# A change to a kernel

A Trainium2 kernel in Tile for eight cores. Each change is traced through the code before it is run; then its result is given, and at the end why.

## The inputs

From the reference program:

~~~python
kernel_name = 'mk_vit_tower_d1_tok_img768_r4_71fe2c'
~~~

The reference program's inputs, by name, type and shape, before any split over the cores:

~~~text
x: bfloat16 [16, 3, 128, 128]
L0_tok_patch_w: bfloat16 [192, 3, 16, 16]
L0_tok_patch_b: bfloat16 [192]
L0_tok_ln_g: bfloat16 [192]
L0_tok_ln_b: bfloat16 [192]
L0_tok_qkv_w: bfloat16 [192, 576]
L0_tok_qkv_b: bfloat16 [576]
L0_tok_proj_w: bfloat16 [192, 192]
L0_tok_proj_b: bfloat16 [192]
L0_tok_ff1_w: bfloat16 [192, 768]
L0_tok_ff1_b: bfloat16 [768]
L0_tok_ff2_w: bfloat16 [768, 192]
L0_tok_ff2_b: bfloat16 [192]
L0_attn_w_in: bfloat16 [576, 192]
L0_attn_w_out: bfloat16 [192, 192]
L0_ffn_w_fc: bfloat16 [768, 192]
L0_ffn_b_fc: bfloat16 [768]
L0_ffn_w_proj: bfloat16 [192, 768]
L0_ffn_b_proj: bfloat16 [192]
L0_ffn_alpha_e: bfloat16 [3]
L0_ffn_alpha_r: bfloat16 [3]
~~~

## The kernel

This version passes the check below.

~~~python
import numpy as np
from concourse import mybir
import concourse.bass as bass
F32 = mybir.dt.float32
BF = mybir.dt.bfloat16
F16 = mybir.dt.float16
I16 = mybir.dt.int16
ALU = mybir.AluOpType
ACT = mybir.ActivationFunctionType
AX = mybir.AxisListType
ET = mybir.EngineType
MAGIC = 12582912.0
O16 = 1536.0
D = 192
FF = 768
NLE = "natural_log_exp_and_others"
def input_shard_spec():
    return {"x": (("core_a", "core_b", "hbm"), None, None, None)}
def _tables():
    c = np.zeros((128, D + 6), np.float32)
    pos = np.arange(64, dtype=np.float32)[:, None]
    i = np.arange(D // 2, dtype=np.float32)[None, :]
    ang = pos / np.power(np.float32(10000.0), 2.0 * i / D)
    pe = np.zeros((64, D), np.float32)
    pe[:, 0::2] = np.sin(ang)
    pe[:, 1::2] = np.cos(ang)
    c[:64, :D] = pe
    c[64:, :D] = pe
    par = (np.arange(128) // 16) % 2
    o = D
    for q in range(2):
        m = (par == q).astype(np.float32)
        c[:, o + q] = m
        c[:, o + 2 + q] = -O16 * m
    c[:, o + 4] = 1e-5
    b = np.zeros((128, 32 + FF), np.float32)
    b[:64, 0:16] = 1.0
    b[64:, 16:32] = 1.0
    for j in range(3):
        for t in range(2):
            for p in range(2):
                u = 2 * j + t
                b[4 * j + 2 * t + p, 32 + u * 128 + p * 64 : 32 + u * 128 + p * 64 + 64] = -1.0
    m = np.zeros((64, D + FF), np.float32)
    h = np.arange(FF)
    e = np.arange(D)
    for base in (0, 32):
        for a, E in enumerate((96, 144, 192)):
            for k, R in enumerate((2, 3, 4)):
                r = base + a * 3 + k
                m[r, :D] = e < E
                m[r, D:] = h < R * E
    return c, b, m
def kernel(tc, ins, outs):
    nc = tc.nc
    with tc.manual_schedule(engines={ET.PE, ET.Activation, ET.DVE, ET.Pool}):
        _body(tc, nc, ins, outs[0])
def _body(tc, nc, ins, out):
    V, S, P, T, SY = nc.vector, nc.scalar, nc.gpsimd, nc.tensor, nc.sync
    cn, bn, mn = _tables()
    bfnp = mybir.dt.np(BF)
    itab = nc.inline_tensor(np.eye(128, dtype=np.float32).astype(bfnp), name="itab")
    ctab = nc.inline_tensor(cn, name="ctab")
    btab = nc.inline_tensor(bn.astype(bfnp), name="btab")
    mtab = nc.inline_tensor(mn.astype(bfnp), name="mtab")
    with (
        tc.sbuf_pool(name="w", bufs=1) as wp,
        tc.sbuf_pool(name="act", bufs=1) as ap,
        tc.psum_pool(name="psS", bufs=1) as psS,
        tc.psum_pool(name="psH", bufs=2) as psH,
        tc.psum_pool(name="psD", bufs=1) as psD,
        tc.psum_pool(name="psA", bufs=2) as psA,
    ):
        def sb(shape, dt, name):
            return ap.tile(list(shape), dt, name=name)
        def wt(shape, dt, name):
            return wp.tile(list(shape), dt, name=name)
        def pa(shape, dt=F32):
            return psA.tile(list(shape), dt, name="pa", tag="pa")
        def ph(shape=(128, 512), dt=F32):
            return psH.tile(list(shape), dt, name="hp", tag="hp")
        def pq(shape=(128, 3, 512), dt=F32):
            return psS.tile(list(shape), dt, name="sp", tag="sp")
        def ph2():
            ts = [ph(), ph()]
            return ts, (lambda u: ts[u // 3][:, (u % 3) * 128 : (u % 3) * 128 + 128])
        def flat(t_):
            return t_.rearrange("p a b -> p (a b)")
        def mm(o_, l, r, first, last=True):
            T.matmul(o_, lhsT=l, rhs=r, start=first, stop=last, skip_group_check=True)
        recvs = {}
        for k, n in (("c1", 4), ("c2", 1), ("c3", 1), ("c4", 2), ("c5", 2)):
            recvs[k] = sb([128, 32, n], F32, "recv_" + k)
        recv6 = sb([96, 8, 16], F32, "recv6")
        gath = sb([128, 2, 4, D], BF, "gath")
        idb = wt([128, 128], BF, "idb")
        S.dma_start(out=idb[:], in_=itab[:])
        S.preload_act_table_set(NLE)
        pw_nat = wt([96, 2, FF], BF, "pw_nat")
        pwin = ins["L0_tok_patch_w"].rearrange("(t p) c h w -> p t (c h w)", p=96)
        for t in range(2):
            SY.dma_start(out=pw_nat[:, t, :], in_=pwin[:, t, :])
        X = wt([96, 16, 128], BF, "X")
        xin = ins["x"].rearrange("b c (h p) w -> c p b h w", p=16)
        Xv = X[:].rearrange("(c p q) n w -> c p q n w", p=16, q=2)
        for k, (c, b, q) in enumerate([(c, b, q) for c in range(3) for b in range(2) for q in range(2)]):
            eng = P if k % 2 else (S if k in (0, 4) else SY)
            eng.dma_start(out=Xv[c, :, q, b * 8 : b * 8 + 8, 0:120], in_=xin[c, :, b, :, q * 8 : q * 8 + 120])
        rows = wt([1, 2048], BF, "rows")
        off = {}
        pos = 0
        def vec(pre, k):
            return ins["L0_" + pre + k][:].unsqueeze(0)
        def rowload(pre, k):
            nonlocal pos
            n = ins["L0_" + pre + k].shape[0]
            P.dma_start(out=rows[0:1, pos : pos + n], in_=vec(pre, k))
            off[k] = pos
            pos += n
        def row(k, a=0, n=None):
            return rows[0:1, off[k] + a : off[k] + a + n]
        def load(eng, src, shape, name, dt=BF):
            t_ = wt(shape, dt, name)
            eng.dma_start(out=t_[0 : src.shape[0]] if src.shape[0] != shape[0] else t_[:], in_=src)
            return t_
        def wsrc(key, pat, p):
            return ins[key].rearrange(pat, p=p)
        g_t = load(SY, ins["L0_tok_ln_g"][:].unsqueeze(0).to_broadcast([128, D]), [128, D], "g_t")
        lb_t = load(SY, ins["L0_tok_ln_b"][:].unsqueeze(0).to_broadcast([128, D]), [128, D], "lb_t")
        ct = load(SY, ctab[:], [128, cn.shape[1]], "ct", F32)
        ff1w = load(SY, wsrc("L0_tok_ff1_w", "(t p) f -> p t f", 96), [97, 2, FF], "ff1w")
        ff2w = load(SY, wsrc("L0_tok_ff2_w", "(t p) f -> p t f", 128), [128, 6, D], "ff2w")
        qkvw = load(SY, wsrc("L0_tok_qkv_w", "(t p) f -> p t f", 96), [97, 2, 3 * D], "qkvw")
        win = load(SY, wsrc("L0_attn_w_in", "(p t) f -> p t f", 96), [96, 6, D], "win")
        mt = load(SY, mtab[:], [64, mn.shape[1]], "mt")
        bt = load(SY, btab[:], [128, bn.shape[1]], "bt")
        wout = load(SY, wsrc("L0_attn_w_out", "(p t) f -> p t f", 96), [96, 2, D], "wout")
        projw = load(SY, wsrc("L0_tok_proj_w", "(t p) f -> p t f", 96), [97, 2, D], "projw")
        wfc = load(SY, wsrc("L0_ffn_w_fc", "(p t) f -> p t f", 128), [128, 6, D], "wfc")
        wpr = load(SY, wsrc("L0_ffn_w_proj", "(t p) f -> p t f", 96), [96, 2, FF], "wpr")
        rowload("tok_", "patch_b")
        P.dma_start(out=ff1w[96:97, 1, :], in_=vec("tok_", "ff1_b"))
        rowload("tok_", "ff2_b")
        P.dma_start(out=qkvw[96:97, 1, :], in_=vec("tok_", "qkv_b"))
        rowload("ffn_", "alpha_e")
        rowload("ffn_", "alpha_r")
        P.dma_start(out=projw[96:97, 1, :], in_=vec("tok_", "proj_b"))
        bfc = load(P, ins["L0_ffn_b_fc"].rearrange("(p t) -> p t", p=128), [128, 6], "bfc")
        rowload("ffn_", "b_proj")
        idf_t = wt([128, 128], F32, "idf")
        idf = idf_t[:]
        pe_t = ct[:, 0:D]
        o = D
        m01 = [ct[0:96, o + q : o + q + 1] for q in range(2)]
        mO = [ct[0:96, o + 2 + q : o + 3 + q] for q in range(2)]
        eps = ct[:, o + 4 : o + 5]
        oblk = bt[:, 0:32]
        dum = wt([128, 512], BF, "dum")
        V.memset(dum[:], 1.0)
        ones = wt([1, 128], BF, "ones")
        V.memset(ones[:], 1.0)
        vbd1 = sb([128, 2, D], BF, "vbd1")
        V.memset(vbd1[:], 0.0)
        vbd2 = sb([128, 2, D], BF, "vbd2")
        V.memset(vbd2[:], 0.0)
        cneg = wt([128, 128], F16, "cneg")
        V.memset(cneg[:], -O16)
        cneg_b = wt([128, 64], BF, "cneg_b")
        V.memset(cneg_b[:], -128.0)
        arow = wt([1, 64], F32, "arow")
        V.memset(arow[:], 0.0)
        one1 = wt([1, 1], F32, "one1")
        V.memset(one1[:], 1.0)
        ones64 = wt([64, 1], BF, "ones64")
        V.memset(ones64[:], 1.0)
        xt_tiles = {}
        for name in ("x0T", "yT", "c1T", "x1T", "zT", "z3T"):
            xt_tiles[name] = [sb([96, 128], BF, name + "0"), sb([97, 128], BF, name + "1")]
            if name != "zT":
                V.memset(xt_tiles[name][1][96:97, :], 1.0)
        nbig = wt([128, 1], F32, "nbig")
        V.memset(nbig[:], -1e30)
        mx = sb([128, 4], F32, "mx")
        V.memset(mx[:], 0.0)
        am4 = sb([128, 2], F32, "am4")
        V.memset(am4[:], 0.0)
        am5 = sb([128, 2], F32, "am5")
        V.memset(am5[:], 0.0)
        dps = psD.tile([128, 512], F32, name="dps")
        def warm(n, cols=512):
            for _ in range(n):
                T.matmul(dps[:, 0:cols], lhsT=dum[:, 0:128], rhs=dum[:, 0:cols], start=True, stop=True, skip_group_check=True)
        def copy_round(o_, src, scale, off_):
            S.activation(o_, src, ACT.Copy, bias=off_, scale=scale)
        def rstd_of(var, n, name):
            p = var.shape[0]
            ln_ = sb([p, n], F32, name + "_l")
            S.activation(ln_[:], var, ACT.Ln, bias=eps[0:p])
            rs = sb([p, n], F32, name + "_rs")
            S.activation(rs[:], ln_[:], ACT.Exp, scale=-0.5)
            return rs
        def ln_stats(src, name):
            st = sb([128, 6], F32, name + "_st")
            V.bn_stats(st[:], src)
            mv = sb([128, 2], F32, name + "_mv")
            V.bn_aggr(mv[:], st[:])
            return mv, rstd_of(mv[:, 1:2], 1, name)
        warm(6)
        pwT = wt([96, 8, D], BF, "pwT")
        pws = [wt([96, 8, 96], BF, f"pws{t}") for t in range(2)]
        pwv = pw_nat[:].rearrange("p t (m s) -> p t s m", s=8)
        V.tensor_copy(pws[0][:], pwv[:, 0])
        S.copy(pws[1][:], pwv[:, 1])
        xp = pq()[:, 0, 0:D]
        tps = [ph([96, 4, D], BF), ph([96, 2, D], BF), pa([96, 2, D], BF)]
        for s_ in range(8):
            tp, si = (tps[0], s_) if s_ < 4 else (tps[s_ // 2 - 1], s_ % 2)
            for t in range(2):
                T.transpose(tp[:, si, t * 96 : t * 96 + 96], pws[t][:, s_, :], idb[0:96, 0:96])
        V.tensor_copy(pwT[:, 0:4, :], tps[0][:])
        S.copy(pwT[:, 4:6, :], tps[1][:])
        V.tensor_copy(pwT[:, 6:8, :], tps[2][:])
        warm(2)
        for s_ in range(8):
            mm(xp, X[:, :, s_::16], pwT[:, s_, :], s_ == 0, False)
        mm(xp, ones[:], row("patch_b", 0, D), False)
        bpe = wt([128, D], F32, "bpe")
        V.tensor_tensor(bpe[:], lb_t[:], pe_t, ALU.add)
        mv, rs = ln_stats(xp, "ln1")
        S.preload_act_table(ACT.Gelu_apprx_tanh)
        xg = sb([128, D], F32, "xg")
        V.scalar_tensor_tensor(xg[:], xp, mv[:, 0:1], g_t[:], ALU.subtract, ALU.mult)
        x0b = sb([128, D], BF, "x0b")
        V.scalar_tensor_tensor(x0b[:], xg[:], rs[:], bpe[:], ALU.mult, ALU.add)
        def evac2(src, name, split=True):
            o_ = xt_tiles[name]
            V.tensor_copy(o_[0][:], src[0][:])
            (S.copy if split else V.tensor_copy)(o_[1][0:96, :], src[1][:])
            return o_
        def transpose_bf(src, name, split=True):
            tp = [pa([96, 128], BF) for t in range(2)]
            for t in range(2):
                T.transpose(tp[t][:], src[:, t * 96 : t * 96 + 96], idb[:])
            return evac2(tp, name, split)
        def ff_hidden(xT, w1, name):
            ts, at = ph2()
            hT = sb([128, 6, 128], BF, name)
            for f in range(6):
                fs = slice(f * 128, f * 128 + 128)
                for kk in range(2):
                    mm(at(f), w1[0 : 96 + kk, kk, fs], xT[kk][:], f % 3 == 0 and kk == 0, kk == 1)
            for i in range(2):
                S.activation(flat(hT[:, 3 * i : 3 * i + 3, :]), ts[i][:, 0:384], ACT.Gelu_apprx_tanh)
            return hT
        V.tensor_copy(idf, idb[:])
        warm(4)
        x0T = transpose_bf(x0b, "x0T", False)
        x0 = sb([128, D], F32, "x0")
        V.scalar_tensor_tensor(x0[:], xg[:], rs[:], bpe[:], ALU.mult, ALU.add)
        warm(1)
        h0 = ff_hidden(x0T, ff1w, "h0")
        warm(1)
        S.preload_act_table_set(NLE)
        cmx = ph
        def colmax(col, p, name):
            ps = cmx()[:, 0:128]
            T.transpose(ps[:, 0:p], col.to_broadcast([p, 128]), idf[0:p, 0:p])
            o_ = sb([128, 1], F32, name)
            jk = sb([128, p], F32, name + "_jk")
            V.tensor_scalar(jk[:], ps[:, 0:p], 1.0 / 127.0, 1e-8 / 127.0, ALU.mult, ALU.max, accum_out=o_[:])
            return o_
        ae = row("alpha_e", 0, 3).unsqueeze(2).to_broadcast([1, 3, 3])
        ar = row("alpha_r", 0, 3).unsqueeze(1).to_broadcast([1, 3, 3])
        wcol = [sb([96, 1], F32, f"wcol{i}") for i in range(2)]
        V.tensor_reduce(wcol[0][:], win[:], AX.XY, ALU.max, apply_absolute_value=True)
        for base in (0, 32):
            V.tensor_tensor(arow[:, base : base + 9].rearrange("p (a b) -> p a b", b=3), ae, ar, ALU.mult)
        yp = [pa([96, 128]) for t in range(2)]
        for t in range(2):
            mm(yp[t][:], row("ff2_b", t * 96, 96), ones[:], True, False)
        for f in range(6):
            for t in range(2):
                mm(yp[t][:], ff2w[:, f, t * 96 : t * 96 + 96], h0[:, f, :], False, f == 5)
        yT = evac2(yp, "yT")
        swi = colmax(wcol[0][:], 96, "swi")
        iwi = sb([128, 1], F32, "iwi")
        V.reciprocal(iwi[:], swi[:])
        wq = sb([96, 6, D], F16, "wq")
        P.tensor_scalar(wq[:], win[:], iwi[0:96], O16, ALU.mult, ALU.add)
        idh = wt([128, 128], F16, "idh")
        P.tensor_copy(idh[:], idb[:])
        sv = sb([128, 4], F32, "sv")
        V.memset(sv[:, 0:1], 1.0)
        V.tensor_copy(sv[:, 1:4], swi[:].to_broadcast([128, 3]))
        fl1 = sb([128, 4], F32, "fl1")
        V.reciprocal(fl1[:], sv[:])
        fk = sb([128, 1], F32, "fk")
        V.tensor_scalar(fk[:], fl1[:, 1:2], fl1[:, 2:3], 4e-8 / 127.0, ALU.mult, ALU.mult)
        V.tensor_scalar_mul(fl1[:], fl1[:], 1e-8 / 127.0)
        def headcols(w, t, par):
            return w[:, t, 2 * D : 3 * D].rearrange("p (h r d) -> p h r d", r=2, d=16)[:, :, par, :]
        def qkv_mms(xT, w, biased):
            qk = [ph([96, 2, 128]), ph([96, 2, 128])]
            vp = pa([128, 2, 96])
            kn = [96, 97 if biased else 96]
            for i in (1, 0):
                for t in range(2):
                    for kk in range(2):
                        mm(qk[i][:, t, :], w[0 : kn[kk], kk, i * D + t * 96 : i * D + t * 96 + 96], xT[kk][0 : kn[kk], :],
                           t == 0 and kk == 0, kk == 1)
            for par in range(2):
                for b in range(2):
                    for kk in range(2):
                        mm(vp[64 * par : 64 * par + 64, b, :], xT[kk][0 : kn[kk], b * 64 : b * 64 + 64],
                           headcols(w, kk, par)[0 : kn[kk]], b == 0 and kk == 0, kk == 1)
            return qk[0], qk[1], vp
        def scores(qT, kbd, init=None):
            sp = pq()
            for part in range(2):
                if part == 0 and init is None:
                    continue
                for j in range(3):
                    for t in range(2):
                        for b in range(2):
                            js = slice(32 * j, 32 * j + 32)
                            T.matmul(sp[64 * b : 64 * b + 64, j, t * 128 : t * 128 + 128],
                                     lhsT=init[js, 0:64] if part == 0 else qT[js, t, b * 64 : b * 64 + 64],
                                     rhs=kbd[js, t, b].rearrange("p r k -> p (r k)"),
                                     start=(t == 0 and (part == 0 or init is None)), stop=True, skip_group_check=True)
            return sp
        def av(cp, aT, vbd, first=True, last=True):
            for j in range(3):
                for t in range(2):
                    for b in range(2):
                        hp_ = 3 * t + j
                        T.matmul(cp[t][32 * j : 32 * j + 32, b * 64 : b * 64 + 64],
                                 lhsT=vbd[:, b, hp_ * 32 : hp_ * 32 + 32],
                                 rhs=aT(2 * j + t, b),
                                 start=(first and b == 0), stop=last, skip_group_check=True)
        def vview(t_, par):
            return t_[64 * par : 64 * par + 64].rearrange("p b (h r d) -> p b h r d", r=2, d=16)[:, :, :, par, :]
        qp, kp, vp = qkv_mms(yT, qkvw, True)
        acp = pa([64, 1])
        mm(acp[:], arow[:], one1[:], True)
        kb1 = sb([96, 2, 2, 2, 64], BF, "kb1")
        kb1v = kb1[:].rearrange("p t b r k -> p (t b) r k")
        kv4 = kp[:].rearrange("p t (b k) -> p (t b) k", b=2)
        qT1 = sb([96, 2, 128], BF, "qT1")
        S.copy(qT1[:], qp[:])
        for par in range(2):
            V.tensor_scalar(kb1v[:, :, par, :], kv4, m01[par], None, ALU.mult)
        for par in range(2):
            S.copy(vview(vbd1, par), vp[64 * par : 64 * par + 64].rearrange("p b (h d) -> p b h d", d=16))
        sp1 = scores(qT1, kb1)
        for j in range(3):
            for t in range(2):
                for b in range(2):
                    js = slice(32 * j, 32 * j + 32)
                    c0 = 256 + t * 128 + b * 64
                    mm(sp1[:, j, c0 : c0 + 64], kb1[js, t, b].rearrange("p r k -> p (r k)"), qT1[js, t, b * 64 : b * 64 + 64], False)
        acol = wt([64, 1], F32, "acol")
        V.tensor_copy(acol[:], acp[:])
        nm1 = sb([128, 12], BF, "nm1")
        for j in range(3):
            V.tensor_reduce(nm1[:, 4 * j : 4 * j + 4], sp1[:, j, 0:256].rearrange("p (u k) -> p u k", k=64), AX.X, ALU.max)
        wqT = wt([96, 2, 3 * D], BF, "wqT")
        def wq_half(kk):
            tp = ph([96, 6, 96], F16)
            for t in range(6):
                T.transpose(tp[:, t, :], wq[:, t, kk * 96 : kk * 96 + 96], idh[0:96, 0:96])
            copy_round(wqT[:, kk, :].rearrange("p (e t) -> p t e", t=6), tp[:], 1.0, -O16)
        wq_half(0)
        nmp = pa([12, 128], BF)
        T.transpose(nmp[:], nm1[:], idb[:])
        nmT = sb([12, 128], BF, "nmT")
        V.tensor_copy(nmT[:], nmp[:])
        warm(1)
        for u in range(6):
            j, t = u // 2, u % 2
            mm(sp1[:, j, 256 + t * 128 : 384 + t * 128], bt[0:12, 32 + u * 128 : 160 + u * 128], nmT[:], False)
        aT1 = sb([128, 6, 128], BF, "aT1")
        for i in range(3):
            S.activation(flat(aT1[:, 2 * i : 2 * i + 2, :]), sp1[:, i, 256:512], ACT.Exp, scale=0.25)
        ahi = wt([64, 1], BF, "ahi")
        V.tensor_copy(ahi[:], acol[:])
        V.tensor_reduce(wcol[1][:], wout[:], AX.XY, ALU.max, apply_absolute_value=True)
        V.tensor_tensor(acol[32:64], acol[32:64], ahi[32:64], ALU.subtract)
        mo = wt([64, FF], BF, "mo")
        V.tensor_scalar(mo[:], mt[:, D:], acol[:], None, ALU.mult)
        warm(1)
        dn1 = ph([96, 2, 128])
        for j in range(3):
            for t in range(2):
                mm(dn1[32 * j : 32 * j + 32, t, :], oblk, aT1[:, 2 * j + t, :], t == 0)
        cp1 = [pa([96, 128]) for t in range(2)]
        av(cp1, lambda u, b: aT1[:, u, b * 64 : b * 64 + 64], vbd1)
        rd1 = sb([96, 2, 128], F32, "rd1")
        S.activation(rd1[:], dn1[:], ACT.Ln)
        S.activation(rd1[:], rd1[:], ACT.Exp, scale=-1.0)
        S.preload_act_table(ACT.Gelu_apprx_tanh)
        w0m = wt([128, 6, D + 1], BF, "w0m")
        w1m = wt([96, 2, FF], BF, "w1m")
        mo6 = mo[:].rearrange("k (p t) -> k t p", t=6)
        def w0_mask(ps, g):
            for i in range(2):
                mm(ps[:, i * D : i * D + D], mo6[:, 2 * g + i, :], mt[:, 0:D], i == 0, True)
                mm(ps[:, 384 + i : 385 + i], mo6[:, 2 * g + i, :], ones64[:], False, True)
        def w0_mul(ps, g):
            gs = slice(2 * g, 2 * g + 2)
            V.tensor_tensor(w0m[:, gs, 0:D], wfc[:, gs, :], ps[:, 0:384].rearrange("p (a b) -> p a b", a=2), ALU.mult)
            V.tensor_tensor(w0m[:, gs, D], bfc[:, gs], ps[:, 384:386], ALU.mult)
        def w1_mask(ps, t, hh):
            mm(ps[0:96, 0:384], mt[:, t * 96 : t * 96 + 96], mo[:, hh * 384 : hh * 384 + 384], True)
        def w1_mul(ps, t, hh):
            hs = slice(hh * 384, hh * 384 + 384)
            V.tensor_tensor(w1m[:, t, hs], wpr[:, t, hs], ps[0:96, 0:384], ALU.mult)
        w0T = wt([97, 2, FF], BF, "w0T")
        def w0_T(tp, t):
            n = 96 + t
            for f in range(6):
                T.transpose(tp[0:n, f, :], w0m[:, f, t * 96 : t * 96 + n], idb[:])
            S.copy(w0T[0:n, t, :].rearrange("p (e t) -> p t e", t=6), tp[0:n])
        w1T = wt([128, 6, D], BF, "w1T")
        def w1_T(tp, g):
            for f3 in range(3):
                f = g * 3 + f3
                for t in range(2):
                    T.transpose(tp[:, f3, t * 96 : t * 96 + 96], w1m[:, t, f * 128 : f * 128 + 128], idb[0:96, 0:96])
            S.copy(w1T[:, g * 3 : g * 3 + 3, :], tp[:])
        ps3 = pq()
        for g in range(3):
            w0_mask(ps3[:, g], g)
        c1T = xt_tiles["c1T"]
        for t in range(2):
            V.tensor_tensor(c1T[t][0:96, :], cp1[t][:], rd1[:, t, :], ALU.mult)
        xt_ = [pa([96, 128]) for t in range(2)]
        for t in range(2):
            mm(xt_[t][:], idb[0:96, 0:96], x0T[t][0:96, :], True, False)
            for kk in range(2):
                mm(xt_[t][:], projw[0 : 96 + kk, kk, t * 96 : t * 96 + 96], c1T[kk][:], False, kk == 1)
        x1T = evac2(xt_, "x1T", split=False)
        warm(1)
        h1 = ff_hidden(x1T, ff1w, "h1")
        S.preload_act_table_set(NLE)
        x1p = pa([128, D])
        for kk in range(2):
            mm(x1p[:], c1T[kk][:], projw[0 : 96 + kk, kk, :], kk == 0, kk == 1)
        x1 = sb([128, D], F32, "x1")
        V.tensor_tensor(x1[:], x1p[:], x0[:], ALU.add)
        for g in range(3):
            w0_mul(ps3[:, g], g)
        x2p = pa([128, D])
        mm(x2p[:], ones[:], row("ff2_b", 0, D), True, False)
        for f in range(6):
            mm(x2p[:], h1[:, f, :], ff2w[:, f, :], False, f == 5)
        wq_half(1)
        x2 = sb([128, D], F32, "x2")
        V.tensor_tensor(x2[:], x2p[:], x1[:], ALU.add)
        swo = colmax(wcol[1][:], 96, "swo")
        b1s = wt([1, D], BF, "b1s")
        bufs = [r[:] for r in recvs.values()] + [recv6[:], gath[:]]
        with tc.collective(replica_groups=[list(range(8))], shared_outs=bufs, sems=8) as cc:
            sems = list(cc.sems)
            def quad(cols, dst):
                n = dst.shape[1]
                V.tensor_reduce(dst, cols.unsqueeze(2).to_broadcast([128, n, 32]), AX.X, ALU.max, apply_transpose=True)
            def send(q, key):
                rv, n = recvs[key], q.shape[1]
                sem = sems.pop(0)
                src = q[0::32].unsqueeze(1).to_broadcast([4, 128, n])
                inc = cc.remote_dma_broadcast_einops(rv[:].rearrange("p (r a) n -> p r a n", a=4), src,
                                                     remote_sem=sem, repeat="R a p n -> S p R a n")
                g_ = sb([128, n if key == "c1" else 1], F32, key + "_g")
                waited = []
                def recv(floor, cols=(0,)):
                    if not waited:
                        cc.wait_inc(sem, inc, acquire=[rv[:]])
                    waited.append(1)
                    for i in cols:
                        src = rv[:, :, i] if key == "c1" else rv[:].rearrange("p x n -> p (x n)")
                        jk = sb([128, src.shape[1]], F32, f"{key}_jk{i}")
                        V.tensor_scalar(jk[:], src, 1.0 / 127.0, floor[:, i : i + 1], ALU.mult, ALU.max, accum_out=g_[:, i : i + 1])
                    return g_
                return recv
            def inv(g_, key):
                iv = sb([128, g_.shape[1]], F32, key + "_iv")
                V.reciprocal(iv[:], g_[:])
                return g_, iv
            def i16(t_):
                v = t_.bitcast(I16)
                if len(v.shape) == 2:
                    return v.rearrange("p (d z) -> p d z", z=2)[:, :, 0]
                return v.rearrange("p n (d z) -> p n d z", z=2)[:, :, :, 0]
            mv2, rs2 = ln_stats(x2[:], "ln2")
            ps3 = pq()
            w1_mask(ps3[:, 0], 0, 0)
            w1_mask(ps3[:, 1], 1, 0)
            w1_mul(ps3[:, 0], 0, 0)
            warm(3)
            zb = sb([128, D], BF, "zb")
            V.tensor_scalar(zb[:], x2[:], mv2[:, 0:1], rs2[:], ALU.subtract, ALU.mult)
            zT = transpose_bf(zb, "zT")
            warm(1)
            z = sb([128, D], F32, "z")
            V.tensor_scalar(z[:], x2[:], mv2[:, 0:1], rs2[:], ALU.subtract, ALU.mult)
            V.tensor_reduce(mx[:, 0:1], z[:], AX.X, ALU.max, apply_absolute_value=True)
            qp, kp, vp = qkv_mms(zT, wqT, False)
            V.tensor_reduce(mx[0:96, 2:3], kp[:], AX.XY, ALU.max, apply_absolute_value=True)
            V.tensor_reduce(mx[0:96, 1:2], qp[:], AX.XY, ALU.max, apply_absolute_value=True)
            V.tensor_reduce(mx[:, 3:4], vp[:], AX.XY, ALU.max, apply_absolute_value=True)
            q1 = sb([128, 4], F32, "q1")
            quad(mx[:], q1[:])
            rcv = send(q1[:], "c1")
            iwo = sb([128, 1], F32, "iwo")
            V.reciprocal(iwo[:], swo[:])
            w1_mul(ps3[:, 1], 1, 0)
            wo = sb([96, 2, D], F16, "wo")
            copy_round(wo[:], wout[:], iwo[0:96], O16)
            woT = wt([96, 2, D], F16, "woT")
            tp = pa([96, 2, 2, 96], F16)
            for kk in range(2):
                for t in range(2):
                    T.transpose(tp[:, kk, t, :], wo[:, t, kk * 96 : kk * 96 + 96], idh[0:96, 0:96])
            copy_round(woT[:].rearrange("p k (e t) -> p k t e", t=2), tp[:], 1.0, -O16)
            warm(6)
            g1 = rcv(fl1, (1, 2))
            i1 = sb([128, 4], F32, "i1")
            V.reciprocal(i1[:, 1:3], g1[:, 1:3])
            tq = sb([96, 2, 128], F16, "tq")
            copy_round(tq[:], qp[:], i1[0:96, 1:2], O16)
            tk = sb([96, 2, 128], F16, "tk")
            V.tensor_scalar(tk[:], kp[:], i1[0:96, 2:3], O16, ALU.mult, ALU.add)
            kb2 = sb([96, 2, 2, 2, 64], F16, "kb2")
            kb2v = kb2[:].rearrange("p t b r k -> p (t b) r k")
            tkv = tk[:].rearrange("p t (b k) -> p (t b) k", b=2)
            for par in range(2):
                V.tensor_scalar(kb2v[:, :, par, :], tkv, -O16, m01[par], ALU.add, ALU.mult)
            warm(2)
            sp2 = scores(tq, kb2, init=cneg)
            rcv(fl1, (3, 0))
            i1b = sb([128, 4], F32, "i1b")
            V.reciprocal(i1b[:], g1[:])
            s4p = g1
            tv = sb([128, 2, 96], F16, "tv")
            copy_round(tv[:], vp[:], i1b[:, 3:4], O16)
            am = sb([128, 1], F32, "am")
            V.tensor_reduce(am[:], sp2[:, :, 0:256], AX.XY, ALU.max, apply_absolute_value=True)
            q2 = sb([128, 1], F32, "q2")
            quad(am[:], q2[:])
            rcv = send(q2[:], "c2")
            s4 = sb([128, 4], F32, "s4")
            V.tensor_tensor(s4[:], s4p[:], sv[:], ALU.mult)
            sqk = sb([128, 1], F32, "sqk")
            V.tensor_scalar(sqk[:], s4[:, 1:2], s4[:, 2:3], 0.25, ALU.mult, ALU.mult)
            fl2 = sb([128, 1], F32, "fl2")
            V.tensor_scalar(fl2[:], i1b[:, 1:2], i1b[:, 2:3], fk[:], ALU.mult, ALU.mult)
            fv = sb([128, 1], F32, "fv")
            V.tensor_scalar(fv[:], i1b[:, 3:4], fl1[:, 3:4], None, ALU.mult)
            for par in range(2):
                copy_round(vview(vbd2, par), tv[64 * par : 64 * par + 64].rearrange("p b (h d) -> p b h d", d=16), 1.0, -O16)
            w0_T(ph([97, 6, 128], BF), 0)
            warm(3)
            w0_T(ph([97, 6, 128], BF), 1)
            warm(4)
            nm2 = sb([128, 12], F32, "nm2")
            V.tensor_reduce(nm2[:].rearrange("p (j u) -> p j u", u=4), sp2[:, :, 0:256].rearrange("p j (u k) -> p j u k", k=64), AX.X, ALU.max, negate=True)
            g2, i2 = inv(rcv(fl2), "c2")
            cm = sb([128, 12], F32, "cm")
            V.tensor_scalar(cm[:], nm2[:], i2[:], MAGIC, ALU.mult, ALU.add)
            se = sb([128, 1], F32, "se")
            t2 = sb([128, 12, 64], F32, "t2")
            e2 = sb([128, 12, 64], F32, "e2")
            s2 = sb([128, 12], F32, "s2")
            for j in range(3):
                js = slice(4 * j, 4 * j + 4)
                V.scalar_tensor_tensor(t2[:, js, :], sp2[:, j, 0:256].rearrange("p (u k) -> p u k", k=64), i2[:],
                                       cm[:, js].unsqueeze(2).to_broadcast([128, 4, 64]), ALU.mult, ALU.add)
                if j == 0:
                    V.tensor_tensor(se[:], g2[:], sqk[:], ALU.mult)
                S.activation(e2[:, js, :], i16(t2[:, js, :]), ACT.Exp, scale=se[:])
            for j in range(3):
                js = slice(4 * j, 4 * j + 4)
                V.reduce_sum(s2[:, js], e2[:, js, :], axis=AX.X)
            am3 = sb([128, 1], F32, "am3")
            V.tensor_reduce(am3[:], s2[:], AX.X, ALU.min, negate=True)
            q3 = sb([128, 1], F32, "q3")
            quad(am3[:], q3[:])
            rcv = send(q3[:], "c3")
            r2 = sb([128, 12], F32, "r2")
            V.reciprocal(r2[:], s2[:])
            p2 = [sb([128, 4, 64], F16, f"p2{j}") for j in range(3)]
            warm(4)
            ps3 = pq()
            for t in range(2):
                w1_mask(ps3[:, t], t, 1)
            mm(ps3[0:1, 2, 0:D], mo[:, 0:1], mt[:, 0:D], True)
            cp2 = [pa([96, 128]) for t in range(2)]
            av(cp2, lambda u, b: cneg_b[:, 0:64], vbd2, True, False)
            pTs = [ph([128, 512], F16), ph([128, 512], F16)]
            pT = lambda u: pTs[u // 3][:, (u % 3) * 128 : (u % 3) * 128 + 128]
            for j in (2, 0, 1):
                js = slice(4 * j, 4 * j + 4)
                (P if j == 2 else V).tensor_tensor(p2[j][:], e2[:, js, :], r2[:, js].unsqueeze(2).to_broadcast([128, 4, 64]), ALU.mult)
            for j in range(3):
                for t in range(2):
                    T.transpose(pT(2 * j + t), flat(p2[j][:, 2 * t : 2 * t + 2, :]), idh[:])
            warm(1)
            g3 = rcv(nbig)
            i3 = sb([128, 1], F32, "i3")
            V.tensor_scalar_mul(i3[:], g3[:], -127.0 * 127.0)
            aT2 = [sb([128, 3, 128], BF, f"aT2{i}") for i in range(2)]
            copy_round(flat(aT2[0][:]), pTs[0][:, 0:384], i3[:], 128.0)
            V.tensor_scalar(flat(aT2[1][:]), pTs[1][:, 0:384], i3[:], 128.0, ALU.mult, ALU.add)
            av(cp2, lambda u, b: aT2[u // 3][:, u % 3, b * 64 : b * 64 + 64], vbd2, False, True)
            for t in range(2):
                V.tensor_reduce(am4[0:96, t : t + 1], cp2[t][:], AX.X, ALU.max, apply_absolute_value=True)
            q4 = sb([128, 2], F32, "q4")
            quad(am4[:], q4[:])
            rcv = send(q4[:], "c4")
            sa = sb([128, 1], F32, "sa")
            V.reciprocal(sa[:], i3[:])
            sav = sb([128, 1], F32, "sav")
            V.tensor_tensor(sav[:], sa[:], s4[:, 3:4], ALU.mult)
            fl4 = sb([128, 1], F32, "fl4")
            V.tensor_tensor(fl4[:], fv[:], i3[:], ALU.mult)
            yq = [ph([96, 128]) for t in range(2)]
            for t in range(2):
                for kk in range(2):
                    mm(yq[t][:], woT[:, kk, t * 96 : t * 96 + 96], cneg[0:96, :], kk == 0, False)
            warm(3)
            zh = sb([128, D], F16, "zh")
            V.tensor_scalar(zh[:], z[:], i1b[:, 0:1], O16, ALU.mult, ALU.add)
            g4, i4 = inv(rcv(fl4), "c4")
            cq = [sb([96, 128], F16, f"cq{t}") for t in range(2)]
            V.tensor_scalar(cq[0][:], cp2[0][:], i4[0:96], O16, ALU.mult, ALU.add)
            copy_round(cq[1][:], cp2[1][:], i4[0:96], O16)
            for kk in range(2):
                for t in range(2):
                    mm(yq[t][:], woT[:, kk, t * 96 : t * 96 + 96], cq[kk][:], False, kk == 1)
            scw = sb([128, 1], F32, "scw")
            V.scalar_tensor_tensor(scw[:], g4[:], sav[:], swo[:], ALU.mult, ALU.mult)
            fl5 = sb([128, 1], F32, "fl5")
            V.tensor_scalar(fl5[:], i4[:], fl4[:], iwo[:], ALU.mult, ALU.mult)
            for t in range(2):
                V.tensor_reduce(am5[0:96, t : t + 1], yq[t][:], AX.X, ALU.max, apply_absolute_value=True)
            q5 = sb([128, 2], F32, "q5")
            quad(am5[:], q5[:])
            rcv = send(q5[:], "c5")
            zs = sb([96, 2, 128], F32, "zs")
            ztp = pa([96, 2, 128], F16)
            for t in range(2):
                T.transpose(ztp[:, t, :], zh[:, t * 96 : t * 96 + 96], idh[:])
            w1_T(pa([128, 3, D], BF), 0)
            warm(4)
            V.tensor_scalar(zs[:], ztp[:], -O16, s4[0:96, 0:1], ALU.add, ALU.mult)
            w1_mul(ps3[:, 0], 0, 1)
            g5, i5 = inv(rcv(fl5), "c5")
            ty = [sb([96, 128], F32, f"ty{t}") for t in range(2)]
            sy = sb([128, 1], F32, "sy")
            V.tensor_tensor(sy[:], g5[:], scw[:], ALU.mult)
            V.tensor_scalar(ty[0][:], yq[0][:], i5[0:96], MAGIC, ALU.mult, ALU.add)
            copy_round(ty[1][:], yq[1][:], i5[0:96], MAGIC)
            r = sb([96, 2, 128], F32, "r")
            st6 = sb([96, 2, 8], F32, "st6")
            for t in range(2):
                V.scalar_tensor_tensor(r[:, t], i16(ty[t][:]), sy[0:96], zs[:, t], ALU.mult, ALU.add)
            for t in range(2):
                V.bn_stats(st6[:, t, 0:6], r[:, t, :])
            V.tensor_reduce(st6[:, :, 6], r[:], AX.X, ALU.max)
            V.tensor_reduce(st6[:, :, 7], r[:], AX.X, ALU.min, negate=True)
            sem = sems.pop(0)
            inc = cc.remote_dma_broadcast_einops(recv6[:], st6[:].rearrange("p t s -> p (t s)"), remote_sem=sem, repeat="R p f -> S p R f")
            w1_mul(ps3[:, 1], 1, 1)
            warm(4)
            cc.wait_inc(sem, inc, acquire=[recv6[:]])
            rv6 = recv6[:].rearrange("p r (t s) -> p r t s", s=8)
            mv6 = sb([96, 2, 2], F32, "mv6")
            for t in range(2):
                V.bn_aggr(mv6[:, t, :], rv6[:, :, t, 0:6])
            rs6 = rstd_of(mv6[:, :, 1], 2, "rs6")
            ext = sb([96, 2, 2], F32, "ext")
            V.tensor_reduce(ext[:], rv6[:, :, :, 6:8].rearrange("p r t s -> p t s r"), AX.X, ALU.max)
            dv = sb([96, 2, 2], F32, "dv")
            V.tensor_tensor(dv[:, :, 0], ext[:, :, 0], mv6[:, :, 0], ALU.subtract)
            V.tensor_tensor(dv[:, :, 1], ext[:, :, 1], mv6[:, :, 0], ALU.add)
            dd = sb([96, 2], F32, "dd")
            V.tensor_reduce(dd[:], dv[:], AX.X, ALU.max)
            dm = sb([96, 2], F32, "dm")
            V.tensor_tensor(dm[:], dd[:], rs6[:], ALU.mult)
            dx = sb([96, 1], F32, "dx")
            V.tensor_reduce(dx[:], dm[:], AX.X, ALU.max)
            rn = [sb([96, 128], F32, f"rn{t}") for t in range(2)]
            for t in range(2):
                (P if t else V).tensor_scalar(rn[t][:], r[:, t], mv6[:, t, 0:1], rs6[:, t : t + 1], ALU.subtract, ALU.mult)
            s6 = colmax(dx[:], 96, "s6")
            i6 = sb([128, 1], F32, "i6")
            V.reciprocal(i6[:], s6[:])
            q6 = sb([96, 2, 128], F16, "q6")
            for t in range(2):
                V.tensor_scalar(q6[:, t], rn[t][:], i6[0:96], O16, ALU.mult, ALU.add)
            so6 = sb([128, 1], F32, "so6")
            S.mul(so6[:], s6[:], -O16)
            x2o = sb([128, D], F32, "x2o")
            S.activation(x2o[:], x2[:], ACT.Identity, bias=so6[:])
            warm(2)
            qtp = pa([128, D], F16)
            for t in range(2):
                T.transpose(qtp[:, t * 96 : t * 96 + 96], q6[:, t, :], idh[0:96, 0:96])
            x3 = sb([128, D], F32, "x3")
            V.scalar_tensor_tensor(x3[:], qtp[:], s6[:], x2o[:], ALU.mult, ALU.add)
            w1_T(pa([128, 3, D], BF), 1)
            mv3, rs3 = ln_stats(x3[:], "ln3")
            S.preload_act_table(ACT.Gelu_apprx_tanh)
            z3 = sb([128, D], BF, "z3")
            V.tensor_tensor(b1s[:], ps3[0:1, 2, 0:D], row("b_proj", 0, D), ALU.mult)
            V.tensor_scalar(z3[:], x3[:], mv3[:, 0:1], rs3[:], ALU.subtract, ALU.mult)
            warm(4)
            z3T = transpose_bf(z3, "z3T", False)
            warm(1)
            h3 = ff_hidden(z3T, w0T, "h3")
            op = pa([128, D])
            mm(op[:], ones[:], b1s[:], True, False)
            for f in range(6):
                mm(op[:], h3[:, f, :], w1T[:, f, :], False, f == 5)
            ob = sb([128, D], BF, "ob")
            V.tensor_tensor(ob[:], op[:], x3[:], ALU.add)
            for b in range(2):
                sem = sems.pop(0)
                inc = cc.remote_dma_broadcast_einops(gath[:, b], ob[64 * b : 64 * b + 64, :], remote_sem=sem,
                                                     repeat="R (i j) f -> S (R i) j f", sizes={"j": 4})
                cc.wait_inc(sem, inc, acquire=[gath[:, b]])
        ov = out.rearrange("b s d -> (b s) d").rearrange("(r b i j) d -> r i b (j d)", r=8, b=2, j=4)
        for b in range(2):
            (SY if b else S).dma_start(out=ov[:, :, b], in_=gath[:, b].rearrange("p j d -> p (j d)"))
~~~

## The check

Each version is built for the chip and then run in the instruction-level simulator with its race detector on. The run must end, and the outputs must be finite and agree with the reference within bounds. A version can fail by a data race, a semaphore race, a deadlock, NaN or inf, wrong values, a read of memory that it has not written, or a refusal by the build. The simulator fills memory that was never written with NaN and refuses most reads of bytes that still belong to an earlier tile. Tile gives a tile its slot at its first write; tiles of one tag take their slots in the order in which the code first writes them, while other ready work may be reordered; a deadlock over slots is found when the kernel is built. The race detector takes semaphore waits and drains, with what follows from them, as order. Queue order serves between TensorE's matmuls and transposes, except in the row-tile case below; on another engine it does not order a compute instruction's write after an earlier compute instruction's read, whatever the distance. It also counts as data races, when nothing orders them, two engines on one PSUM bank and 32-partition quadrant, reads included; two matmuls from different row tiles of one tiling mode into one bank and quadrant; and two Pool instructions in which different Q7 cores both read or both write the same 16 partitions, the cores being counted from each operand's start partition. A wait on an engine's compute instruction covers its earlier compute instructions. Most reads of SBUF or PSUM bytes last written under another tensor's name are refused, padding included.

## Change 1, to the kernel above

~~~diff
--- before.py
+++ after.py
@@ -59,7 +59,6 @@
     V, S, P, T, SY = nc.vector, nc.scalar, nc.gpsimd, nc.tensor, nc.sync
     cn, bn, mn = _tables()
     bfnp = mybir.dt.np(BF)
-    itab = nc.inline_tensor(np.eye(128, dtype=np.float32).astype(bfnp), name="itab")
     ctab = nc.inline_tensor(cn, name="ctab")
     btab = nc.inline_tensor(bn.astype(bfnp), name="btab")
     mtab = nc.inline_tensor(mn.astype(bfnp), name="mtab")
@@ -93,19 +92,18 @@
             recvs[k] = sb([128, 32, n], F32, "recv_" + k)
         recv6 = sb([96, 8, 16], F32, "recv6")
         gath = sb([128, 2, 4, D], BF, "gath")
+        X = wt([96, 8, 128], BF, "X")
+        Xb = X[:].rearrange("(c b g) r w -> b c g (r w)", c=3, b=2)
+        for b in range(2):
+            (SY if b else P).dma_start(out=Xb[b], in_=ins["x"][b].rearrange("c (g r) w -> c g (r w)", r=8))
         idb = wt([128, 128], BF, "idb")
-        S.dma_start(out=idb[:], in_=itab[:])
         S.preload_act_table_set(NLE)
-        pw_nat = wt([96, 2, FF], BF, "pw_nat")
-        pwin = ins["L0_tok_patch_w"].rearrange("(t p) c h w -> p t (c h w)", p=96)
+        pwn = [wt([96, FF], BF, f"pwn{t}") for t in range(2)]
         for t in range(2):
-            SY.dma_start(out=pw_nat[:, t, :], in_=pwin[:, t, :])
-        X = wt([96, 16, 128], BF, "X")
-        xin = ins["x"].rearrange("b c (h p) w -> c p b h w", p=16)
-        Xv = X[:].rearrange("(c p q) n w -> c p q n w", p=16, q=2)
-        for k, (c, b, q) in enumerate([(c, b, q) for c in range(3) for b in range(2) for q in range(2)]):
-            eng = P if k % 2 else (S if k in (0, 4) else SY)
-            eng.dma_start(out=Xv[c, :, q, b * 8 : b * 8 + 8, 0:120], in_=xin[c, :, b, :, q * 8 : q * 8 + 120])
+            (S if t else SY).dma_start(out=pwn[t][:], in_=ins["L0_tok_patch_w"][t * 96 : t * 96 + 96].rearrange("p c h w -> p (c h w)"))
+        S.preload_act_table_set(NLE)
+        P.memset(idb[:], 1.0)
+        P.affine_select(idb[:], idb[:], [[-1, 128]], ALU.is_equal, 0.0, base=0, channel_multiplier=1)
         rows = wt([1, 2048], BF, "rows")
         off = {}
         pos = 0
@@ -205,24 +203,31 @@
             mv = sb([128, 2], F32, name + "_mv")
             V.bn_aggr(mv[:], st[:])
             return mv, rstd_of(mv[:, 1:2], 1, name)
-        warm(6)
-        pwT = wt([96, 8, D], BF, "pwT")
-        pws = [wt([96, 8, 96], BF, f"pws{t}") for t in range(2)]
-        pwv = pw_nat[:].rearrange("p t (m s) -> p t s m", s=8)
-        V.tensor_copy(pws[0][:], pwv[:, 0])
-        S.copy(pws[1][:], pwv[:, 1])
+        warm(3)
+        pwT = [wt([128, 6, 96], BF, f"pwT{t}") for t in range(2)]
+        XT = wt([128, 3, 2, 16, 8], BF, "XT")
         xp = pq()[:, 0, 0:D]
-        tps = [ph([96, 4, D], BF), ph([96, 2, D], BF), pa([96, 2, D], BF)]
-        for s_ in range(8):
-            tp, si = (tps[0], s_) if s_ < 4 else (tps[s_ // 2 - 1], s_ % 2)
-            for t in range(2):
-                T.transpose(tp[:, si, t * 96 : t * 96 + 96], pws[t][:, s_, :], idb[0:96, 0:96])
-        V.tensor_copy(pwT[:, 0:4, :], tps[0][:])
-        S.copy(pwT[:, 4:6, :], tps[1][:])
-        V.tensor_copy(pwT[:, 6:8, :], tps[2][:])
-        warm(2)
-        for s_ in range(8):
-            mm(xp, X[:, :, s_::16], pwT[:, s_, :], s_ == 0, False)
+        def pw_T(t):
+            tp = pa([128, 6, 96], BF)
+            for k in range(6):
+                T.transpose(tp[:, k, :], pwn[t][:, k * 128 : k * 128 + 128], idb[0:96, 0:96])
+            S.copy(pwT[t][:], tp[:])
+        Xw = X[:].rearrange("p r (w q) -> p w r q", q=16)
+        Xp = []
+        for i, (w0, nw, f) in enumerate(((0, 4, V.tensor_copy), (4, 2, S.copy), (6, 2, V.tensor_copy))):
+            t_ = wt([96, nw, 8, 16], BF, f"Xp{i}")
+            f(t_[:], Xw[:, w0 : w0 + nw])
+            Xp += [t_[:, k].rearrange("p r q -> p (r q)") for k in range(nw)]
+        pw_T(0)
+        for i in range(2):
+            tp = ph([128, 4, 96], BF)
+            for w in range(4):
+                T.transpose(tp[:, w, :], Xp[4 * i + w], idb[0:96, 0:96])
+            V.tensor_copy(XT[:, :, :, :, 4 * i : 4 * i + 4], tp[:].rearrange("p w (c h u) -> p c u h w", c=3, u=2))
+        pw_T(1)
+        for t in range(2):
+            for k in range(6):
+                mm(xp[:, t * 96 : t * 96 + 96], XT[:, k // 2, k % 2].rearrange("p h w -> p (h w)"), pwT[t][:, k, :], t == 0 and k == 0, False)
         mm(xp, ones[:], row("patch_b", 0, D), False)
         bpe = wt([128, D], F32, "bpe")
         V.tensor_tensor(bpe[:], lb_t[:], pe_t, ALU.add)
~~~

### Trace

1. The hunks, in order.
- `itab` is dropped from the inline tables.
- The 12 image DMAs into `X` [96,16,128] become two into `X` [96,8,128]. `pw_nat` becomes `pwn[0]`, `pwn[1]` [96,768]. `idb` is built by `P.memset` and `P.affine_select`. A second `S.preload_act_table_set(NLE)` is added.
- Patch embedding: `warm(6)` becomes `warm(3)`, and `pws`, the old `pwT` and `tps` go. New are `pwT[t]` [128,6,96], `XT` [128,3,2,16,8], `Xp0..2`, two `pa` tiles, two `ph` tiles and 12 matmuls into `xp`.

2. Does anything still read `itab`, `pw_nat` or `pws`? `itab` was read only by `S.dma_start(out=idb[:], in_=itab[:])`, which is removed. The other two had readers only in the replaced block. No stale name remains.

3. Identity. `P.memset(idb[:], 1.0)` writes all 128x128. `affine_select` with pattern `[[-1, 128]]`, base 0 and multiplier 1 forms p - j, keeps the input where it equals 0 and fills 0.0 elsewhere. Row 0 keeps column 0, row 64 column 64, row 127 column 127. That is `eye(128)`, exact in bf16. Both Pool instructions start at partition 0 on 128 partitions, so core k meets only its own 16, and Tile tracks the read after write. PE, V (`idf`) and P (`idh`) read the tile later under the same name.

4. Image layout. `"(c b g) r w -> b c g (r w)"` with c=3, b=2 leaves g=16, so partition p = 32c + 16b + g. The source `x[b]` is viewed `"c (g r) w -> c g (r w)"` with r=8, so image row = 8g + r. Both sides are [3,16,1024].
- b=0 fills partitions 0-15, 32-47, 64-79; b=1 fills 16-31, 48-63, 80-95. All 96 rows are written in full, each once.

5. Is that destination pattern usable? `Xb[b]` has dim 0 stepping 32 partitions (count 3), dim 1 stepping one partition (count 16), then 1024 elements. The Trainium skill's DMA rules warn that a non-leading SBUF dim stepping whole partitions builds and runs but mis-addresses on the chip. The old code indexed `Xv[c, :, q, ...]`, leaving one partition dim.
- Under the flat reading the rows land as in step 4. Under the chip's reading g=1 would start 2048 bytes further along partition 0, past `X`'s own row, and `X` rows 1-15 would stay unwritten.
- Which reading do this build and simulator take? The printed lines give one hint. In `send`, `q[0::32].unsqueeze(1)` sends partitions 0, 32, 64, 96 into a free index `a`. The `gath` broadcast takes `ob` as `(i j) f`, where j steps one partition behind i. Both pass, but through `remote_dma_broadcast_einops`, whose body is not shown and may split the transfer. The hint favours flat addressing without proving it, so this stays the open risk.

6. Weight layout. `patch_w[t*96 : t*96+96]` as `"p c h w -> p (c h w)"` gives column 256c + 16h + w, 768 wide. Slice k of 128 covers c = k//2 and half u = k%2, and inside it the index is 16(h%8) + w. k=0 is c 0 rows 0-7; k=3 is c 1 rows 8-15; k=5 is c 2 rows 8-15.
- `T.transpose(tp[:, k, :], ...)` turns [96,128] into [128,96]. The bf16 output runs are 96 long and each starts at a multiple of 192 bytes, so every pair is an aligned word. The tile takes 6*96*2 = 1152 bytes, inside one bank.

7. `Xp` pieces. `Xw` is [96, w 8, r 8, q 16]. Pieces (0,4), (4,2), (6,2) cover w 0-7, and `Xp` ends with 8 entries of [96,128] with column 16r + q, matching step 6's inner index. V writes `Xp0` and `Xp2`, S writes `Xp1`; the tiles are separate.

8. Transposes of the image. For i=0, w=0..3 use `Xp[0..3]`; for i=1, `Xp[4..7]`. Each puts 96 columns (c b g) into `tp[:, w, :]`; the tile holds 768 bytes. The evacuation reads `"p w (c h u) -> p c u h w"` with c=3, u=2, h=16, so column = 32c + 2h + u. With h = 8b + hp and g = 2hp + u, that equals 32c + 16b + g, agreeing with step 4. Example: c=1, b=1, g=5 is column 53 = 32 + 2*10 + 1, so h=10, u=1: patch row 2 of image 1, lower half.

9. Is that copy encodable? The input has free dims [32,3], [1,2], [2,16], [96,4]: four of them. The output `XT[:, :, :, :, 4i:4i+4]` steps 256, 128, 8, 1, and its first three merge. The Trainium skill describes an engine operand as a start address plus the step and count pairs of a 4-D layout, with channels counted separately, so four free dims fit. V may read bf16 from PSUM at an element-aligned address and writes SBUF here. Both halves together fill w 0-7 of `XT`.

10. Matmuls. The stationary `XT[:, k//2, k%2]` is [128, 16*8], contiguous, and its column 8h + w = 64b + 8hp + w, the token order used by `pe_t` and the output. The moving operand `pwT[t][:, k, :]` is [128,96]. Contraction over (r q), summed over six k, gives all 768 terms.
- Start flags: only t=0, k=0 has start, clearing the bank's bits. t=0, k=1..5 add to columns 0-95. t=1, k=0 meets clear bits on columns 96-191 and overwrites, then k=1..5 add. The `patch_b` matmul then adds over 0-191. A second start would have cost nothing but bits already used; there is none.

11. Slots and engine order. `pa` takes two slots for `pw_T(0)` and `pw_T(1)`, each evacuated by `S.copy(pwT[t][:], tp[:])`; the two `ph` tiles are evacuated by V. Later `pa` and `ph` users wait on those reads.
- PE order: `pw_T(0)`, image half 0, half 1, `pw_T(1)`, matmuls. S order: copy `Xp1`, evacuate `pwT[0]`, then `pwT[1]`. V order: `Xp0`, `Xp2`, two `XT` copies. Half 1 needs `Xp1` and `Xp2`, both issued earlier. No cycle appears. PE fills and evacuations overlap only in different banks, since the `pa` and `ph` tiles take one bank each.

12. Space per partition: old 3072 + 4096 + 3072 + 3072 = 13312 bytes; new 2048 + 3072 + 2304 + 1536 + 2048 = 11008. SBUF use falls. The repeated table preload names the set already active, and `S.copy` needs only copy, which every set holds.

13. Weighing. The index algebra closes end to end, the accumulation flags close at `t == 0 and k == 0`, and slots and space close. The riskiest new access is the two-level partition destination `Xb[b]`. If flat addressing is not what the simulator applies, it would show as a read of unwritten `X` rows or a refused pattern. Step 4 covers it under flat addressing, and the partition-stepping sources in `send` and `gath` lean that way. The expectation is a pass, with that DMA as the main doubt.

Verdict before the run: it passes the check (chance of passing: 69 in 100).

### Result

The version read memory that it had not written, or went out of bounds.

~~~text
concourse.bass_interp.WorkerFailure: Worker process crashed during simulation: 1 (exit code 1), 2 (exit code 1), 3 (exit code 1), 5 (exit code 1), 6 (exit code 1), 7 (exit code 1)
Worker 1 raised ValueError: X_121: access pattern [[32768, 3], [1, 16384]] at element offset 0, with 2-byte elements, spans bytes [0, 32768) of each partition, counted from the tensor's first byte there, but the tensor's bytes there are [0, 2048). On trn2 a run past the end does not wrap into the next partition: it lands on whatever is allocated after the tensor in the same one. Keep the access inside the tensor, or allocate one tensor that covers the whole range
(The other workers' errors are in this exception's `raised`, and on stderr.)
~~~

## Trying a fix

Step 5 found it. `X_121` at offset 0 is `Xb[0]`: 32768 elements are 32 partitions of 1024, and 16384 are 16 merged rows. Inside one partition they span 32768 bytes against 2048. The repair needs one contiguous partition block per DMA; `Xb[1]` needs it too.

~~~diff
--- before.py
+++ after.py
@@ -94,7 +94,9 @@
         gath = sb([128, 2, 4, D], BF, "gath")
         X = wt([96, 8, 128], BF, "X")
-        Xb = X[:].rearrange("(c b g) r w -> b c g (r w)", c=3, b=2)
         for b in range(2):
-            (SY if b else P).dma_start(out=Xb[b], in_=ins["x"][b].rearrange("c (g r) w -> c g (r w)", r=8))
+            xsrc = ins["x"][b].rearrange("c (g r) w -> c g (r w)", r=8)
+            for c in range(3):
+                p0 = 32 * c + 16 * b
+                (SY if b else P).dma_start(out=X[p0 : p0 + 16].rearrange("p r w -> p (r w)"), in_=xsrc[c])
         idb = wt([128, 128], BF, "idb")
         S.preload_act_table_set(NLE)
~~~

Each destination now has one partition dim of 16 and a 1024-element run, exactly the 2048-byte row. The six blocks start at 0, 32, 64 and 16, 48, 80, covering all 96 partitions once. Space and layout are unchanged. The added risk is six transfers instead of two, still under the original twelve. The identity and the four-dimensional `XT` copies have built but may hide a second fault; the index algebra of steps 6 to 10 recounts correctly. Chance of passing: 86 in 100.

The patched version passed the check.

The run confirms that `X` is filled in bounds and that identity, index algebra and flags agree with the reference; the patched version was not run on a chip. This cures the fault and gives up only two image transfers for six. The cause's "needs one contiguous partition block per DMA" is too strict: one partition dim suffices, and `q[0::32]` steps by 32. No run tested either queue's blocks alone.

## Why change 1 failed

The deciding rule is in the message and in the Trainium skill's DMA page: an SBUF-side partition comes from dim 0 alone, and later steps run on inside that partition's row. Before the change, `Xv[c, :, q, ...]` fixed c and q by index and left one partition dim. A chip would be harmed: the skill reports the form as measured on trn2, building, running and landing in unrelated SBUF bytes. This kernel on a chip: not run.

The trace in hindsight. Step 5 found the line and computed the right consequence, "g=1 would start 2048 bytes further along partition 0", then called flat addressing likelier. Its evidence does not hold: `q[0::32]` steps 32 partitions in dim 0 only, and the `ob` pattern passes through a helper whose splitting is not printed. Step 13 repeated that lean. The cited rule, measured on trn2, outweighed both, and was enough to count the pattern as a fault; which form the check's failure would take it did not settle.

Step 10 ends with a false aside. A second start at t=1, k=0 would clear the whole bank's bits, and the `patch_b` matmul would then overwrite columns 0-95 instead of adding. The code has no such start, so nothing follows from it. The sums in step 12 and the indices in steps 4 and 8 recount correctly, and the patched version, which keeps that layout, passed.

To carry over. For any DMA with an SBUF side (the skill exempts a destination walked through a DGE shape register), and above all where a rearranged view merges several DMAs into one, find the dims of the view that step partitions: only dim 0 may. A later one with a count above 1 stays in the same partition and runs past the tensor's row there, so split the DMA until one partition dim is left.
